# Graph attention over sorted edges, with residual and layer normalisation

A Trainium2 kernel in raw Bass, and a series of changes to it. Each change is traced through the code, then its result is given.

The kernel first projects `x` into the tables `xs_dram` and `xr_dram`, then walks over windows of 4096 edges, each split into 8 groups of 4 edge columns, with window data double-buffered by `b`. For each group TensorE transposes edges and one-hot rows into PSUM, ScalarE copies them to SBUF, and TensorE forms products in `ps_z` to which VectorE adds the sender rows that GPSIMD gathers. VectorE and ScalarE then compute the mish activation in `tbuf`, the logits, their segment maxima and the softmax weights; `messages` scales the rows and `sums` accumulates them per receiver in `ps_sum`. A last stage divides by the weight sum, adds the residual, normalises and stores 128 rows. The engines run as separate instruction streams ordered by counting semaphores, many of which rise by one per group, so that `at(w, g)` is the count after group `g` of window `w`; a second path handles unsorted edges.

## The inputs

The reference program's inputs, by name, type and shape:

~~~text
x: float32 [6250, 128]
src: int32 [206250]
dst: int32 [206250]
edge_attr_128: float32 [206250, 128]
L0_gnn_Ws_k: float32 [128, 4, 32]
L0_gnn_Ws_b: float32 [4, 32]
L0_gnn_Wr_k: float32 [128, 4, 32]
L0_gnn_Wr_b: float32 [4, 32]
L0_gnn_We_k: float32 [128, 4, 32]
L0_gnn_We_b: float32 [4, 32]
L0_gnn_attn_w: float32 [32, 1]
L0_gnn_attn_b: float32 [1]
~~~

## The kernel

This version passes the check below. Parts that the changes do not touch are left out, as marked.

~~~python
from contextlib import ExitStack
import concourse.bass as bass
from concourse import mybir
F32 = mybir.dt.float32
I32 = mybir.dt.int32
BF16 = mybir.dt.bfloat16
ALU = mybir.AluOpType
ACT = mybir.ActivationFunctionType
AX = mybir.AxisListType
P = 128
D = 128
H = 4
HD = D // H
T = 32
CAP = P * T
GT = 4
GROUPS = [(a, GT) for a in range(0, T, GT)]
NG = len(GROUPS)
ZC = D + H
NT = 4
GN = 125
FAR = 2.0 ** 100
TINY = 1e-30
EPS = 1e-5
PREP = 6
AHEAD = 4
SEG_A, SEG_B, SEG_C = 3, 3, 5
ENDS_READ = 2
SEG = SEG_A + SEG_B + SEG_C
FA = 9
FIN_READ = 5
FIN = FA + 1
MSG_NEXT = {4: [0, 1], 5: [2], 6: [3], 7: [4]}
MSG_LAST = {0: [5], 1: [6], 2: [7]}
SUM_NEXT = {5: [0], 6: [1], 7: [2, 3]}
SUM_LAST = {0: [4], 1: [5], 2: [6], 3: [7]}
NCONST = 3
NLATER = 10
VCONST = 12
IOTAS = 11
SEARCH = 3
FLAG = 3
X_LOADS = [(0, 4), (4, 12), (12, 24), (24, 36), (36, 50)]
TABLE_STORES = [(0, 16), (16, 32), (32, 44), (44, 50)]
XR_STORES = [(0, 28), (28, 50)]
ROW_PARTS = [(0, 112), (112, GN)]
LN2 = 0.6931471805599453
ZMAX = 20.0
def gat_kernel(nc, x, src, dst, edges, ws_k, ws_b, wr_k, wr_b, we_k, we_b, attn_w, attn_b, out):
    N = x.shape[0]
    E = edges.shape[0]
    W = -(-E // (CAP - 50))
    S = -(-E // W)
    M = CAP - S
    J = N // GN
    EP = E // GN
    assert N == J * GN and E == GN * EP and W % 2 == 1 and W > 6 and N > 2 * P
    assert X_LOADS[-1][1] == J and TABLE_STORES[-1][1] == J and XR_STORES[-1][1] == J
    BATCHES = [(a, min(GT, J - a)) for a in range(0, J, GT)]
    NB = len(BATCHES)
    ctx = ExitStack()
    with ctx:
        def sb(name, shape, dt=F32):
            return ctx.enter_context(nc.sbuf_tensor(name, shape, dt))
        def sem(name):
            return ctx.enter_context(nc.semaphore(name))
        xs_dram = nc.dram_tensor("xs_table", [N, D], F32).ap()
        xr_dram = nc.dram_tensor("xr_table", [N, D], F32).ap()
        max_dram = nc.dram_tensor("max_table", [N + GN, H], F32).ap()
        acc_dram = nc.dram_tensor("acc_table", [N + GN, ZC], F32).ap()
        z_dram = nc.dram_tensor("z_rows", [E, D], F32).ap()
        logit_dram = nc.dram_tensor("logit_rows", [E, H], F32).ap()
        edge_buf = sb("edge_buf", [P, 2, T, D])
        gath = sb("gath", [P, 2, T, D])
        Z = sb("Z", [P, 2, T * ZC])
# ... lines 76 to 90 left out
        far_ends = sb("far_ends", [P, 2, 2, H])
        logit = sb("logit", [P, 2, H, T])
        run_max = sb("run_max", [P, H, T])
        row_max = sb("row_max", [P, H, T])
        seg_max = sb("seg_max", [P, H, T])
        shifted = sb("shifted", [P, H, T])
        item_far = sb("item_far", [H, P, 2])
        item_val = sb("item_val", [H, P, 2])
        item_pen = sb("item_pen", [H, 2 * P + 1])
        item_run = sb("item_run", [H, 2 * P])
        item_max = sb("item_max", [H, 2 * P])
        ends_max = sb("ends_max", [P, 2, H, T])
        nat = sb("nat", [1, W + 1])
        prev = sb("prev", [1, W])
        bad = sb("bad", [1, 3 * W + 2])
        base_in = sb("base_in", [1, 2, W], I32)
        base_i = sb("base_i", [1, W], I32)
        base_row = sb("base_row", [1, W + 2])
        base_f = sb("base_f", [P, W + 2])
# ... lines 110 to 123 left out
        wr_sb = sb("wr_sb", [P, D])
        bias_in = sb("bias_in", [GN, 2, D])
        bias_s = sb("bias_s", [GN, D])
        bias_r = sb("bias_r", [GN, D])
        attn_in = sb("attn_in", [P, H, HD])
        attn_bias = sb("attn_bias", [P, 1])
        c_one = sb("c_one", [P, 1])
        c_ln2 = sb("c_ln2", [P, 1])
        c_eps = sb("c_eps", [P, 1])
        ones = sb("ones", [P, 1])
        x_in = sb("x_in", [P, 2, D])
        den = sb("den", [P, H])
        has = sb("has", [P, H])
        rden = sb("rden", [P, H])
        att = sb("att", [P, D])
        att2 = sb("att2", [P, D])
        rcv = sb("rcv", [P, D])
        y = sb("y", [P, D])
        stats = sb("stats", [P, 6])
        mv = sb("mv", [P, 2])
        lnv = sb("lnv", [P, 1])
        rstd = sb("rstd", [P, 1])
        y_out = sb("y_out", [P, 2, D])
        counts = sb("counts", [GN, 2])
        next_first = sb("next_first", [GN, 1], I32)
        flag_f = sb("flag_f", [1, 1])
# ... lines 150 to 154 left out
        flatZ = Z[:, :, :].rearrange("p b f -> p (b f)")
        x_all = flatZ[0:GN, 0:J * D].rearrange("p (j d) -> p j d", d=D)
        xr_stage = x_all
        dst_all = flatZ[0:GN, J * D:J * D + EP].bitcast(I32)
        flatOH = onehot[:, :, :].rearrange("p b f -> p (b f)")
        xs_stage = flatOH[0:GN, 0:J * D].rearrange("p (j d) -> p j d", d=D)
        fall = gath[0:GN, 1, :, :].rearrange("p t d -> p (t d)")[:, 0:EP - 1]
        def ps(name, shape):
            return ctx.enter_context(nc.psum_tensor(name, shape, F32))
        ps_edgeT = ps("ps_edgeT", [P, GT, P])
        ps_onehotT = ps("ps_onehotT", [P, GT, P])
        ps_z = [ps(f"ps_z{i}", [P, GT, D]) for i in range(2)]
        ps_ratio = ps("ps_ratio", [P, GT * D])
        ps_sum = ps("ps_sum", [P, 512])
        ps_dve = ps("ps_dve", [P, 512])
        attn_row = ps_dve[:, 0:D]
        local = ps_dve[:, D:D + 2 * T].rearrange("p (b t) -> p b t", t=T)
        weight = ps_dve[:, D + 2 * T:D + 2 * T + T * H].rearrange("p (t h) -> p t h", h=H)
        ps_ends = ps("ps_ends", [P, 512])
        def halves(ap):
            return ap.bitcast(BF16)[:, 1::2]
        s_const = sem("s_const")
        s_later = sem("s_later")
        s_xall = [sem(f"s_xall{i}") for i in range(len(X_LOADS))]
        s_dall = sem("s_dall")
        s_pool = sem("s_pool")
        s_vconst = sem("s_vconst")
        s_xT_ps = sem("s_xT_ps")
        s_xT = sem("s_xT")
        s_xs_ps = sem("s_xs_ps")
        s_xs = sem("s_xs")
# ... lines 186 to 245 left out
        past_max, past_w = sem("past_max"), sem("past_w")
        def at(w, g):
            return w * NG + g + 1
        def wait(eng, s, value):
            if not isinstance(value, int) or value > 0:
                eng.wait_ge(s, value)
        def wait_apart(eng, s, value, past):
            eng.wait_ge(s, value)
            eng.sem_inc(past, 1)
        def there(w):
            return not isinstance(w, int) or 0 <= w < W
        def after(w, b, g):
            return (w, b, g + 1) if g + 1 < NG else (w + 1, 1 - b, 0)
        def two_after(w, b, g):
            return after(*after(w, b, g))
        def before(w, b, g):
            return (w, b, g - 1) if g else (w - 1, 1 - b, NG - 1)
        def run(eng, window):
            window(0, 0, 0)
            window(1, 1, 0)
            with eng.Fori(1, W // 2) as i:
                window(i * 2, 0, i)
                window(i * 2 + 1, 1, i)
            window(W - 1, 0, W // 2)
            window(W, 1, W // 2)
            window(W + 1, 0, W // 2 + 1)
        GTILES = E // GN
# ... lines 273 to 290 left out
        g_src = src_i[0:GN, 0, 0:1]
        g_dst = dst_i[0:GN, 0, 0:1]
        g_den, g_has, g_rden = den[0:GN, :], has[0:GN, :], rden[0:GN, :]
        g_att, g_att2, g_rcv, g_y = att[0:GN, :], att2[0:GN, :], rcv[0:GN, :], y[0:GN, :]
        g_stats, g_mv, g_lnv, g_rstd = stats[0:GN, :], mv[0:GN, :], lnv[0:GN, :], rstd[0:GN, :]
        g_out = y_out[0:GN, 0, :]
        col = lambda a, n: g_small[:, a:a + n]
        g_dstf, g_self, g_trash, g_lead, g_first, g_move, g_moved = [col(c, 1) for c in range(7)]
        g_logit, g_max, g_tmax, g_newmax, g_shift, g_w, g_sum_w = [col(8 + H * c, H) for c in range(7)]
        p_edge = ps_edgeT[:, 0, 0:GN]
        p_z = ps_z[0][0:GN, 0, :]
        p_dst = ps_z[1][0:GN, 0, 0:GN]
        p_logit = ps_onehotT[0:GN, :, 0:GN]
        p_sum = ps_sum[0:GN, 0:ZC]
        KD = [21, 14, 10]
        KA = [5, 1, 2]
        KP = [3, 2, 0]
        def general(eng, path):
            eng.wait_ge(s_flag, FLAG)
            flag = eng.value_load(flag_i[0:1, 0:1], min_val=0, max_val=E)
            with eng.If(flag > 0):
                eng.wait_ge(s_sorted_done, 1)
                path(eng)
        def rows(table, i):
            return table[bass.ds(i * GN, GN), :]
        def general_sp(sp):
            past = lambda s, value: wait_apart(sp, s, value, past_sp)
            sp.wait_ge(g_made, 5)
            for w in range(J + 1):
                sp.dma_start(rows(max_dram, w), g_fill[:, 0:H]).then_inc(g_init, 16)
                sp.dma_start(rows(acc_dram, w), g_fill[:, H:H + ZC]).then_inc(g_init, 16)
            sp.wait_ge(g_init, 16 * (2 * J + 2))
            with sp.Fori(0, GTILES) as i:
# ... lines 324 to 336 left out
            with sp.Fori(0, J) as i:
# ... lines 338 to 342 left out
                past(g_store[2], i * 16 + 16)
        def general_pool(pool):
            past = lambda s, value: wait_apart(pool, s, value, past_pool)
            at_rows = lambda index: bass.IndirectOffsetOnAxis(ap=index, axis=0)
            nc.gpsimd.iota(g_iota[:, 0:1], pattern=[[0, 1]], base=GN, channel_multiplier=-1).then_inc(g_made, 1)
            nc.gpsimd.iota(g_iota[:, 1:2], pattern=[[0, 1]], base=N, channel_multiplier=1).then_inc(g_made, 1)
            nc.gpsimd.iota(g_down_i[:, :], pattern=[[-1, GN]], base=GN, channel_multiplier=0).then_inc(g_made, 1)
            pool.wait_ge(g_init, 16 * (2 * J + 2))
            with pool.Fori(0, GTILES) as i:
                for landed in g_load[0][1:]:
# ... lines 353 to 366 left out
        def general_pe(pe):
            unit = ident[0:GN, 0:GN]
            with pe.Fori(0, GTILES) as i:
                pe.wait_ge(g_load[0][0], i * 16 + 16)
                nc.tensor.transpose(p_edge, g_edge, unit).then_inc(g_pe[0], 1)
                pe.wait_ge(g_act[0], i * KA[0] + 1)
                nc.tensor.matmul(p_z, g_edgeT, we_sb[:, :], start=True, stop=True).then_inc(g_pe[0], 1)
                pe.wait_ge(g_dve[0], i * KD[0] + 11)
                nc.tensor.matmul(p_dst, g_dst_wide, unit, start=True, stop=True)
# ... lines 376 to 378 left out
            with pe.Fori(0, GTILES) as i:
                pe.wait_ge(g_dve[1], i * KD[1] + 2)
                nc.tensor.matmul(p_dst, g_dst_wide, unit, start=True, stop=True).then_inc(g_pe[1], 1)
                pe.wait_ge(g_dve[1], i * KD[1] + 13)
                nc.tensor.matmul(p_sum, g_same, g_msg, start=True, stop=True).then_inc(g_pe[1], 1)
        def general_act(act):
            with act.Fori(0, GTILES) as i:
                act.wait_ge(g_pe[0], i * KP[0] + 1)
                nc.scalar.copy(g_edgeT, p_edge).then_inc(g_act[0], 1)
                act.wait_ge(g_dve[0], i * KD[0] + 5)
                for k, (f, bias, scale) in enumerate(((ACT.Exp, 0.0, 1.0), (ACT.Square, c_one[0:GN, 0:1], 1.0),
                                                      (ACT.Ln, c_one[0:GN, 0:1], 1.0),
                                                      (ACT.Exp, c_ln2[0:GN, 0:1], -1.0))):
                    nc.scalar.activation(g_t, g_t, f, bias=bias, scale=scale).then_inc(g_act[0], 1)
                    act.wait_ge(g_act[0], i * KA[0] + 2 + k)
            with act.Fori(0, GTILES) as i:
                act.wait_ge(g_dve[1], i * KD[1] + 12)
                nc.scalar.activation(g_w, g_shift, ACT.Exp).then_inc(g_act[1], 1)
            with act.Fori(0, J) as i:
                act.wait_ge(g_dve[2], i * KD[2] + 9)
                nc.scalar.activation(g_lnv, mv[0:GN, 1:2], ACT.Ln, bias=c_eps[0:GN, 0:1]).then_inc(g_act[2], 1)
                act.wait_ge(g_act[2], i * KA[2] + 1)
                nc.scalar.activation(g_rstd, g_lnv, ACT.Exp, scale=-0.5).then_inc(g_act[2], 1)
        def general_dve(dve):
            V = nc.vector
            def stepper(c, i):
                done = [0]
                def step(instruction):
                    instruction.then_inc(g_dve[c], 1)
                    done[0] += 1
                    if done[0] < KD[c]:
                        wait_apart(dve, g_dve[c], i * KD[c] + done[0], past_dve)
                    return done[0]
                return step
            def widen_receivers(step):
                step(V.tensor_copy(g_dstf, g_dst))
                step(V.tensor_copy(g_dst_wide, g_dstf.to_broadcast([GN, GN])))
            def find_same(step):
                step(V.tensor_scalar(g_same, p_dst, g_dstf, None, ALU.is_equal))
                step(V.tensor_tensor(g_rank, g_same, g_down, ALU.mult))
                step(V.tensor_reduce(g_lead, g_rank, AX.X, ALU.max))
                step(V.tensor_tensor(g_first, g_lead, g_self, ALU.is_equal))
                step(V.tensor_tensor(g_move, g_dstf, g_trash, ALU.subtract))
                step(V.tensor_tensor(g_moved, g_move, g_first, ALU.mult))
                step(V.tensor_tensor(g_index[:, :], g_moved, g_trash, ALU.add))
            heads = lambda ap: ap.rearrange("p (h d) -> p h d", h=H)
            wide = lambda ap: ap.unsqueeze(2).to_broadcast([GN, H, HD])
            V.memset(g_fill[:, 0:H], -FAR).then_inc(g_made, 1)
            V.memset(g_fill[:, H:H + ZC], 0.0).then_inc(g_made, 1)
            dve.wait_ge(g_made, 5)
            V.tensor_copy(g_self, g_iota[:, 0:1]).then_inc(g_made, 1)
# ... lines 430 to 458 left out
            with dve.Fori(0, GTILES) as i:
# ... lines 460 to 470 left out
                dve.wait_ge(g_act[1], i * KA[1] + 1)
                V.tensor_copy(g_msg[:, D:ZC], g_w).then_inc(past_w, 1)
                wait_apart(dve, past_w, i + 1, past_dve)
                step(V.tensor_tensor(heads(g_msg[:, 0:D]), heads(g_z), wide(g_w), ALU.mult))
                dve.wait_ge(g_pe[1], i * KP[1] + 2)
                step(V.tensor_tensor(g_new, g_new, p_sum, ALU.add))
            with dve.Fori(0, J) as i:
# ... lines 478 to 480 left out
                step(V.tensor_scalar(g_den, g_acc[:, D:ZC], TINY, None, ALU.max))
                step(V.tensor_scalar(g_has, g_acc[:, D:ZC], 0.0, None, ALU.is_gt))
                step(V.reciprocal(g_rden, g_den))
                step(V.tensor_tensor(heads(g_att), heads(g_acc[:, 0:D]), wide(g_rden), ALU.mult))
                step(V.tensor_tensor(heads(g_rcv), heads(g_xr), wide(g_has), ALU.mult))
                step(V.tensor_tensor(g_att2, g_att, g_rcv, ALU.subtract))
                step(V.tensor_tensor(g_y, g_att2, g_x, ALU.add))
                step(V.bn_stats(g_stats, g_y))
                step(V.bn_aggr(g_mv, g_stats))
                dve.wait_ge(g_act[2], i * KA[2] + 2)
                step(V.tensor_scalar(g_out, g_y, mv[0:GN, 0:1], rstd[0:GN, 0:1], ALU.subtract, ALU.mult))
        xT_ps = [ps_edgeT, ps_onehotT]
        xs_ps = ps_z
        block = ctx.enter_context(nc.Block())
        @block.sync
        def _(sp):
            def load_edges(b, start):
                sp.dma_start(edge_buf[:, b, :, :],
                             edges[bass.ds(start, CAP), :].rearrange("(p t) d -> p t d", t=T))\
                    .then_inc(edge_landed[b], 16)
            def load_senders(b, start):
                sp.dma_start(src_i[:, b, :], src[bass.ds(start, CAP)].rearrange("(p t) -> p t", t=T))\
                    .then_inc(src_landed[b], 16)
            def next_senders(b, rounds, start):
                for g, (_, n) in enumerate(GROUPS):
                    sp.wait_ge(gath_landed[b][g], rounds * (16 * n))
                load_senders(b, start)
            def load_receiver_indices(b, start):
                sp.dma_start(dst_i[:, b, :], dst[bass.ds(start, CAP)].rearrange("(p t) -> p t", t=T))\
                    .then_inc(dst_landed[b], 16)
            def first_row(w):
                return sp.value_load(base_i[0:1, bass.ds(w, 1)], min_val=0, max_val=N - P)
            def load_receivers(b, row):
                sp.dma_start(xr_buf[:, b, :], xr_dram[bass.ds(row, P), :]).then_inc(xr_landed[b], 16)
            def load_own(b, row):
                sp.dma_start(xr_in[:, b, :], xr_dram[bass.ds(row, P), :]).then_inc(own_xr_landed[b], 16)
                sp.dma_start(x_in[:, b, :], x[bass.ds(row, P), :]).then_inc(x_landed[b], 16)
            def store(w, b, row):
                wait_apart(sp, fin, w * FIN + FIN, past_sp)
                wait_apart(sp, stored, w * 16 + 17, past_sp)
                sp.dma_start(out[bass.ds(row, P), :], y_out[:, b, :]).then_inc(stored, 16)
            def load(w, b, start):
                wait_apart(sp, edgeT_ps, at(w - 2, NG - 1), past_sp)
                load_edges(b, start)
                wait_apart(sp, z_ready, at(w - 2, NG - 1), past_sp)
                load_receivers(b, first_row(w))
                wait_apart(sp, prep, (w - 1) * PREP, past_sp)
                load_receiver_indices(b, start)
            def finish(w, b):
                store(w, b, first_row(w))
                load_own(b, first_row(w + 2))
            sp.sem_inc(stored, 17)
            xw = x.rearrange("(p j) d -> p j d", j=J)
            for c, (a, z) in enumerate(X_LOADS):
                for lo, hi in ROW_PARTS:
                    sp.dma_start(x_all[lo:hi, a:z, :], xw[lo:hi, a:z, :]).then_inc(s_xall[c], 16)
            load_edges(0, 0)
            def store_columns(table, stage, a, z, landed):
                tw = table.rearrange("(p j) d -> p j d", j=J)
                for lo, hi in ROW_PARTS:
                    sp.dma_start(tw[lo:hi, a:z, :], stage[lo:hi, a:z, :]).then_inc(landed, 16)
            for a, z in TABLE_STORES:
                sp.wait_ge(s_xs, -(-z // GT))
                store_columns(xs_dram, xs_stage, a, z, s_table)
            by_part = dst.rearrange("(p j) -> p j", j=EP)
            sp.dma_start(dst_all, by_part).then_inc(s_dall, 16)
            sp.dma_start(next_first[0:GN - 1, :], by_part[1:GN, 0:1], allow_slow_non_contiguous=True)\
                .then_inc(s_dall, 16)
            sp.dma_start(next_first[GN - 1:GN, :], by_part[GN - 1:GN, EP - 1:EP], allow_slow_non_contiguous=True)\
                .then_inc(s_dall, 16)
            for a, z in XR_STORES:
                sp.wait_ge(s_xs, NB + -(-z // GT))
                store_columns(xr_dram, xr_stage, a, z, s_xrtable)
            sp.wait_ge(s_xrtable, 16 * 2 * len(XR_STORES))
# ... lines 555 to 590 left out
        def _(pool):
            nc.gpsimd.memset(ident[:, :], 0.0).then_inc(s_pool, 1)
            pool.wait_ge(s_pool, 1)
            nc.gpsimd.affine_select(out=ident[:, :], in_=ident[:, :], compare_op=ALU.not_equal, fill=1.0,
                                    base=0, pattern=[[-1, P]], channel_multiplier=1).then_inc(s_pool, 1)
            nc.gpsimd.iota(iota_i[:, :], pattern=[[1, P]], base=0, channel_multiplier=0).then_inc(s_pool, 1)
            nc.gpsimd.iota(iota_pi[:, :], pattern=[[0, 1]], base=0, channel_multiplier=1).then_inc(s_pool, 1)
            def gathers(w, b):
                for g, (a, n) in enumerate(GROUPS):
                    if not isinstance(w, int) or at(w, g) > AHEAD:
                        wait_apart(pool, z_ready, at(w, g) - AHEAD, past_pool)
                    for t in range(a, a + n):
                        nc.gpsimd.indirect_dma_start(
                            gath[:, b, t, :], None, xs_dram,
                            bass.IndirectOffsetOnAxis(ap=src_i[:, b, t:t + 1], axis=0))\
                            .then_inc(gath_landed[b][g], 16)
            pool.wait_ge(s_table, 16 * 2 * len(TABLE_STORES))
            pool.wait_ge(src_landed[0], 16)
            gathers(0, 0)
            pool.wait_ge(s_search, SEARCH)
            pool.wait_ge(src_landed[1], 16)
            gathers(1, 1)
            with pool.Fori(1, W // 2) as i:
                for b in range(2):
                    pool.wait_ge(src_landed[b], i * 16 + 16)
                    gathers(i * 2 + b, b)
            pool.wait_ge(src_landed[0], (W // 2) * 16 + 16)
            gathers(W - 1, 0)
            general(pool, general_pool)
        @block.tensor
        def _(pe):
            def turn_x(i):
                a, n = BATCHES[i]
                for c, (lo, hi) in enumerate(X_LOADS):
                    if a < hi and lo < a + n:
                        pe.wait_ge(s_xall[c], 32)
                wait(pe, s_xT, i - 1)
                for j in range(n):
                    tr = nc.tensor.transpose(xT_ps[i % 2][:, j, 0:GN], x_all[:, a + j, :], ident[0:GN, 0:GN])
                tr.then_inc(s_xT_ps, 1)
            def times(i, done, weights):
                a, n = BATCHES[i]
                wait(pe, s_xs, done - 1)
                for j in range(n):
                    mm = nc.tensor.matmul(xs_ps[done % 2][0:GN, j, :], xT_all[:, a + j, :], weights[:, :],
                                          start=True, stop=True)
                mm.then_inc(s_xs_ps, 1)
# ... lines 638 to 652 left out
            def count_unsorted():
                pe.wait_ge(s_search, SEARCH)
                pe.wait_ge(base_ready, 1)
                nc.tensor.matmul(ps_ends[0:1, 64:66], ones[0:GN, 0:1], counts[:, :], start=True, stop=True)\
                    .then_inc(s_count, 1)
            def turn(w, b, k, g):
                a, n = GROUPS[g]
                if g == 0:
                    pe.wait_ge(edge_landed[b], k * 16 + 16)
                wait(pe, edgeT_ready, at(w, g) - 1)
                for j in range(n):
                    tr = nc.tensor.transpose(ps_edgeT[:, j, :], edge_buf[:, b, a + j, :], ident[:, :])
                tr.then_inc(edgeT_ps, 1)
                pe.wait_ge(onehot_ready, at(w, g))
                wait(pe, onehotT_ready, at(w, g) - 1)
                for j in range(n):
                    tr = nc.tensor.transpose(ps_onehotT[:, j, :].bitcast(BF16)[:, 0:P],
                                             halves(OHv[:, b, a + j, :]), ident_half[:, :])
                tr.then_inc(onehotT_ps, 1)
            def products(w, b, k, g):
                a, n = GROUPS[g]
                q = g % 2
                pe.wait_ge(edgeT_ready, at(w, g))
                pe.wait_ge(onehotT_ready, at(w, g))
                wait(pe, z_ready, at(w, g) - 2)
                if g == 0:
                    pe.wait_ge(xr_landed[b], k * 16 + 16)
                for j in range(n):
                    nc.tensor.matmul(ps_z[q][:, j, :], edgeT[:, q, j, :], we_sb[:, :], start=True, stop=False)
                    mm = nc.tensor.matmul(ps_z[q][:, j, :], onehotT[:, q, j, :], xr_buf[:, b, :],
                                          start=False, stop=True)
                mm.then_inc(z_ps, 1)
            def sums(w, b, g):
                a, n = GROUPS[g]
                if g == 0:
                    wait(pe, fin, (w - 1) * FIN + FIN_READ)
                pe.wait_ge(msg_ready, at(w, g))
                for t in range(a, a + n):
                    mm = nc.tensor.matmul(ps_sum[:, 0:ZC], OHv[:, b, t, :], Zv[:, b, t, :],
                                          start=(t == 0), stop=(t == T - 1))
                mm.then_inc(sum_ready, 1)
            def ends_to_row(w, b):
                pe.wait_ge(seg, w * SEG + SEG_A)
                for c, ends in enumerate((row_max[:, :, 0], row_max[:, :, T - 1],
                                          far_ends[:, b, 0, :], far_ends[:, b, 1, :])):
                    tr = nc.tensor.transpose(ps_ends[0:H, c * P:(c + 1) * P], ends, ident[:, :])
                tr.then_inc(ends_ps, 1)
            def maxima_back(w):
                wait_apart(pe, seg, w * SEG + SEG_A + SEG_B, past_pe)
                im = item_max[:, :].rearrange("h (p k) -> h k p", k=2)
                for c in range(2):
                    tr = nc.tensor.transpose(ps_ends[:, c * H:(c + 1) * H], im[:, c, :], ident[0:H, 0:H])
                tr.then_inc(back_ps, 1)
            def window(w, b, k):
                for g in range(NG):
# ... lines 708 to 732 left out
        def _(act):
            act.dma_start(ws_sb[:, :], ws_k.rearrange("f h d -> f (h d)")).then_inc(s_const, 16)
            one_row = lambda v: v.rearrange("(o h) d -> o (h d)", o=1).to_broadcast([GN, D])
            for k, bias in enumerate((ws_b, we_b)):
                act.dma_start(bias_in[:, k, :], one_row(bias)).then_inc(s_const, 16)
            nc.scalar.preload_act_table_set("natural_log_exp_and_others")
            act.dma_start(src_i[:, 0, :], src[0:CAP].rearrange("(p t) -> p t", t=T)).then_inc(src_landed[0], 16)
# ... lines 740 to 759 left out
            for i, (a, n) in enumerate(BATCHES):
                act.wait_ge(s_xT_ps, i + 1)
                nc.scalar.copy(xT_all[:, a:a + n, :], xT_ps[i % 2][:, 0:n, 0:GN]).then_inc(s_xT, 1)
            act.wait_ge(s_vconst, VCONST)
            def copy_edgeT(w, b, g):
                n = GROUPS[g][1]
                q = g % 2
                act.wait_ge(edgeT_ps, at(w, g))
                wait(act, z_ps, at(w, g) - 2)
                nc.scalar.copy(edgeT[:, q, 0:n, :], ps_edgeT[:, 0:n, :]).then_inc(edgeT_ready, 1)
            def copy_onehotT(w, b, g):
                n = GROUPS[g][1]
                q = g % 2
                act.wait_ge(onehotT_ps, at(w, g))
                wait(act, z_ps, at(w, g) - 2)
                nc.scalar.copy(onehotT[:, q, 0:n, :], ps_onehotT[:, 0:n, :].bitcast(BF16)[:, :, 0:P])\
                    .then_inc(onehotT_ready, 1)
            def ratio_step(w, g, k):
                tb = tbuf[:, g % NT, 0:GROUPS[g][1] * D]
                if k == 0:
                    act.wait_ge(clamped, at(w, g))
                    nc.scalar.activation(tb, tb, ACT.Exp).then_inc(exp_done, 1)
                elif k == 1:
                    act.wait_ge(exp_done, at(w, g))
                    nc.scalar.activation(tb, tb, ACT.Square, bias=c_one[:, 0:1]).then_inc(sq_done, 1)
                elif k == 2:
                    act.wait_ge(sq_done, at(w, g))
                    nc.scalar.activation(tb, tb, ACT.Ln, bias=c_one[:, 0:1]).then_inc(ln_done, 1)
                else:
                    act.wait_ge(ln_done, at(w, g))
                    wait(act, mish_ready, at(w, g) - 1)
                    nc.scalar.activation(ps_ratio[:, 0:GROUPS[g][1] * D], tb, ACT.Exp, bias=c_ln2[:, 0:1],
                                         scale=-1.0).then_inc(ratio_ready, 1)
            def items(w):
                act.wait_ge(ends_ps, w + 1)
                nc.scalar.copy(item_val[:, :, :].rearrange("h p k -> h k p"),
                               ps_ends[0:H, 0:2 * P].rearrange("h (k p) -> h k p", k=2)).then_inc(items_ready, 1)
                nc.scalar.copy(item_far[:, :, :].rearrange("h p k -> h k p"),
                               ps_ends[0:H, 2 * P:4 * P].rearrange("h (k p) -> h k p", k=2))\
                    .then_inc(items_ready, 1)
            def weights(w, b):
                act.wait_ge(seg, w * SEG + SEG)
                nc.scalar.activation(Zv[:, b, :, D:ZC].rearrange("p t h -> p h t"), shifted[:, :, :], ACT.Exp)\
                    .then_inc(w_ready, 1)
            def inverse_std(w):
                act.wait_ge(fin, w * FIN + FA)
                nc.scalar.activation(lnv[:, :], mv[:, 1:2], ACT.Ln, bias=c_eps[:, 0:1]).then_inc(rstd_step, 1)
                act.wait_ge(rstd_step, w * 2 + 1)
                nc.scalar.activation(rstd[:, :], lnv[:, :], ACT.Exp, scale=-0.5).then_inc(rstd_step, 1)
            def window(w, b, k):
                for g in range(NG):
# ... lines 811 to 834 left out
        def _(dve):
            nc.vector.memset(attn_cols[:, :], 0.0).then_inc(s_vconst, 1)
            nc.vector.memset(c_one[:, :], 1.0).then_inc(s_vconst, 1)
            nc.vector.memset(c_ln2[:, :], LN2).then_inc(s_vconst, 1)
            nc.vector.memset(c_eps[:, :], EPS).then_inc(s_vconst, 1)
            nc.vector.memset(ones[:, :], 1.0).then_inc(s_vconst, 1)
# ... lines 841 to 845 left out
            nc.vector.tensor_copy(iota_p[:, :], iota_pi[:, :]).then_inc(s_vconst, 1)
            nc.vector.tensor_copy(ident_half[:, :], ident[:, :]).then_inc(s_vconst, 1)
            def row_steps(part):
                if part == 0:
# ... lines 850 to 895 left out
            dve.wait_ge(s_base_ps, 1)
            nc.vector.tensor_copy(base_f[:, :], ps_ends[:, 0:W + 2]).then_inc(base_ready, 1)
            dve.wait_ge(base_ready, 1)
            def look_for_unsorted():
                dve.wait_ge(s_dall, 48)
                nc.vector.tensor_tensor(fall, dst_all[:, 1:EP], dst_all[:, 0:EP - 1], ALU.is_lt).then_inc(s_search, 1)
                nc.vector.tensor_tensor(counts[:, 1:2], next_first[:, :], dst_all[:, EP - 1:EP], ALU.is_lt)\
                    .then_inc(s_search, 1)
                dve.wait_ge(s_search, 1)
                nc.vector.tensor_reduce(counts[:, 0:1], fall, AX.X, ALU.add).then_inc(s_search, 1)
            def raise_flag():
                dve.wait_ge(s_count, 1)
                nc.vector.tensor_copy(bad[:, 3 * W:3 * W + 2], ps_ends[0:1, 64:66]).then_inc(s_flag, 1)
                dve.wait_ge(s_flag, 1)
                nc.vector.tensor_reduce(flag_f[:, :], bad[:, :], AX.X, ALU.add).then_inc(s_flag, 1)
                dve.wait_ge(s_flag, 2)
                nc.vector.tensor_copy(flag_i[:, :], flag_f[:, :]).then_inc(s_flag, 1)
            def last_rows():
                delta, start = base_f[:, W:W + 1], base_f[:, W + 1:W + 2]
                nc.vector.tensor_scalar(iota_d[:, :], iota_f[:, :], iota_p[:, 0:1], None, ALU.subtract)\
                    .then_inc(s_shift, 1)
                nc.vector.tensor_scalar(early[:, :], iota_f[:, :], start, None, ALU.is_lt).then_inc(s_shift, 1)
                nc.vector.tensor_scalar(own[:, :], iota_p[:, :], start, None, ALU.is_ge).then_inc(s_shift, 1)
                dve.wait_ge(s_shift, 2)
                nc.vector.scalar_tensor_tensor(out=shift[:, :], in0=iota_d[:, :], scalar=delta, in1=early[:, :],
                                               op0=ALU.is_equal, op1=ALU.mult).then_inc(s_shift, 1)
# ... lines 922 to 940 left out
            def one_hots(w, b, g):
                a, n = GROUPS[g]
                wait(dve, sum_ready, at(w - 2, g))
                dve.wait_ge(prep, w * PREP + 1)
                nc.vector.tensor_tensor(OHv[:, b, a:a + n, :],
                                        iota_f[:, :].unsqueeze(1).to_broadcast([P, n, P]),
                                        local[:, b, a:a + n].unsqueeze(2).to_broadcast([P, n, P]),
                                        ALU.is_equal).then_inc(onehot_ready, 1)
            def add_gathered(w, b, k, g):
                a, n = GROUPS[g]
                dve.wait_ge(z_ps, at(w, g))
                if g == 0 and not there(w - 1):
                    dve.wait_ge(s_xrtable, 16 * 2 * len(XR_STORES))
                dve.wait_ge(gath_landed[b][g], k * (16 * n) + 16 * n)
                nc.vector.tensor_tensor(Zv[:, b, a:a + n, 0:D], ps_z[g % 2][:, 0:n, :],
                                        gath[:, b, a:a + n, :], ALU.add).then_inc(z_ready, 1)
            def clamp(w, b, g):
                a, n = GROUPS[g]
                dve.wait_ge(z_ready, at(w, g))
                tb = tbuf[:, g % NT, 0:n * D].rearrange("p (t d) -> p t d", d=D)
                nc.vector.tensor_scalar(tb, Zv[:, b, a:a + n, 0:D], ZMAX, None, ALU.min).then_inc(clamped, 1)
            def mish(w, b, g):
                a, n = GROUPS[g]
                dve.wait_ge(ratio_ready, at(w, g))
                tb = tbuf[:, g % NT, 0:n * D].rearrange("p (t d) -> p t d", d=D)
                ratio = ps_ratio[:, 0:n * D].rearrange("p (t d) -> p t d", d=D)
                nc.vector.scalar_tensor_tensor(out=tb, in0=ratio, scalar=1.0, in1=Zv[:, b, a:a + n, 0:D],
                                               op0=ALU.subtract, op1=ALU.mult, reverse0=True)\
                    .then_inc(mish_ready, 1)
            def score(w, b, g):
                n = GROUPS[g][1]
                dve.wait_ge(mish_ready, at(w, g))
                tb = tbuf[:, g % NT, 0:n * D].rearrange("p (t d) -> p t d", d=D)
                row = attn_row.unsqueeze(1)
                nc.vector.tensor_tensor(tb, tb, row.to_broadcast([P, n, D]), ALU.mult).then_inc(scored, 1)
            def reduce_heads(w, b, g):
                a, n = GROUPS[g]
                dve.wait_ge(scored, at(w, g))
                tb = tbuf[:, g % NT, 0:n * D].rearrange("p (t h d) -> p t h d", h=H, d=HD)
                nc.vector.tensor_reduce(logit[:, b, :, a:a + n].rearrange("p h t -> p t h"), tb, AX.X, ALU.add)\
                    .then_inc(logit_ready, 1)
            def maxima_in_partitions(w, b):
                base = w * SEG
                lg = logit[:, b, :, :].rearrange("p h t -> p (h t)")
                run_ = run_max[:, :, :].rearrange("p h t -> p (h t)")
                row_ = row_max[:, :, :].rearrange("p h t -> p (h t)")
                dve.wait_ge(logit_ready, at(w, NG - 1))
                nc.vector.tensor_scalar(lg, lg, attn_bias[:, 0:1], None, ALU.add).then_inc(seg, 1)
                dve.wait_ge(seg, base + 1)
                nc.vector.tensor_tensor_scan(run_, pen[:, b, 0:H * T], lg, 0.0, ALU.add, ALU.max).then_inc(seg, 1)
                dve.wait_ge(seg, base + 2)
                nc.vector.tensor_tensor_scan(row_[:, ::-1], pen[:, b, 1:H * T + 1][:, ::-1], run_[:, ::-1], 0.0,
                                             ALU.add, ALU.max).then_inc(seg, 1)
            def maxima_over_partitions(w):
# ... lines 995 to 1004 left out
                nc.vector.tensor_tensor_scan(item_max[:, ::-1], item_pen[:, 1:2 * P + 1][:, ::-1],
                                             item_run[:, ::-1], 0.0, ALU.add, ALU.max).then_inc(seg, 1)
            def subtract_maxima(w, b, part):
                base = w * SEG + SEG_A + SEG_B
# ... lines 1009 to 1027 left out
            def weights_near(w, b):
                dve.wait_ge(w_ready, w + 1)
                nc.vector.tensor_copy(weight, Zv[:, b, :, D:ZC]).then_inc(w_near, 1)
            def messages(w, b, g):
                a, n = GROUPS[g]
                dve.wait_ge(w_near, w + 1)
                zz = Zv[:, b, a:a + n, 0:D].rearrange("p t (h d) -> p t h d", h=H)
                ww = weight[:, a:a + n, :].unsqueeze(3).to_broadcast([P, n, H, HD])
                nc.vector.tensor_tensor(zz, zz, ww, ALU.mult).then_inc(msg_ready, 1)
            def attended(w, b, k, part):
# ... lines 1038 to 1040 left out
                if part == 0:
                    dve.wait_ge(sum_ready, at(w, NG - 1))
                    nc.vector.tensor_scalar(den[:, :], ps_sum[:, D:ZC], TINY, None, ALU.max).then_inc(fin, 1)
                    nc.vector.tensor_scalar(has[:, :], ps_sum[:, D:ZC], 0.0, None, ALU.is_gt).then_inc(fin, 1)
                elif part == 1:
                    dve.wait_ge(fin, base + 2)
# ... lines 1047 to 1054 left out
            def moments(w, b, k, part):
                base = w * FIN
                if part == 0:
                    dve.wait_ge(fin, base + 5)
                    nc.vector.tensor_tensor(att2[:, :], att[:, :], rcv[:, :], ALU.subtract).then_inc(fin, 1)
                elif part == 1:
                    dve.wait_ge(x_landed[b], k * 16 + 16)
                    dve.wait_ge(fin, base + 6)
                    nc.vector.tensor_tensor(y[:, :], att2[:, :], x_in[:, b, :], ALU.add).then_inc(fin, 1)
                elif part == 2:
                    dve.wait_ge(fin, base + 7)
# ... lines 1066 to 1069 left out
            def normalise(w, b, k):
                dve.wait_ge(rstd_step, w * 2 + 2)
                if there(w - 2) and there(w + 1):
                    dve.wait_ge(stored, w * 16 + 1)
                if not there(w + 1):
                    last_normalise(b)
                    return
                nc.vector.tensor_scalar(y_out[:, b, :], y[:, :], mv[:, 0:1], rstd[:, 0:1], ALU.subtract, ALU.mult)\
                    .then_inc(fin, 1)
            def last_normalise(b):
                dve.wait_ge(stored, (W - 1) * 16 + 1)
                nc.vector.tensor_scalar(att[:, :], y[:, :], mv[:, 0:1], rstd[:, 0:1], ALU.subtract, ALU.mult)\
                    .then_inc(moved_ps, 1)
                dve.wait_ge(moved_ps, 2)
                nc.vector.scalar_tensor_tensor(out=y_out[:, b, :], in0=att[:, :], scalar=own[:, 0:1],
                                               in1=ps_z[0][:, 0, :], op0=ALU.mult, op1=ALU.add).then_inc(fin, 1)
            def aside(w, b, k, g, part):
                if g == 3 and there(w - 1):
                    subtract_maxima(w - 1, 1 - b, part)
                if g == 4 and there(w - 2):
                    attended(w - 2, b, k - 1, part)
                if g == 5 and there(w - 2):
                    moments(w - 2, b, k - 1, part)
                if (g, part) in ((4, 3), (6, 2)) and there(w + 1) and there(w):
                    prepare(w + 1, 1 - b, k + b if b else k, 1 if g == 4 else 2)
            def all_messages(w, b, g):
                for m in MSG_NEXT.get(g, []) if there(w - 1) else []:
                    messages(w - 1, 1 - b, m)
                for m in MSG_LAST.get(g, []) if there(w - 2) else []:
                    messages(w - 2, b, m)
# ... lines 1100 to 1141 left out
_INS = ["x", "src", "dst", "edge_attr_128", "L0_gnn_Ws_k", "L0_gnn_Ws_b", "L0_gnn_Wr_k", "L0_gnn_Wr_b",
        "L0_gnn_We_k", "L0_gnn_We_b", "L0_gnn_attn_w", "L0_gnn_attn_b"]
def kernel(**inputs):
# ... lines 1145 to 1150 left out
    for name in _INS:
        a = _np.ascontiguousarray(inputs[name])
        arrays[f"in_{name}_dram"] = a
        args.append(nc.dram_tensor(f"in_{name}_dram", a.shape, _mybir.dt.from_np(a.dtype), kind="ExternalInput").ap())
    shape = tuple(inputs["x"].shape)
    args.append(nc.dram_tensor("out_0_dram", shape, _mybir.dt.float32, kind="ExternalOutput").ap())
# ... lines 1157 to 1160 left out
~~~

## The check

Each version is built for the chip and then run in the instruction-level simulator with its race detector on. The run must end, and the outputs must be finite and agree with the reference within bounds. A version can fail by a data race (a PSUM bank conflict among them), a semaphore race, a deadlock, NaN or inf, wrong values, a read of memory that it has not written, or a refusal by the build. The simulator fills memory that was never written with NaN and refuses most reads of bytes that still belong to an earlier tile.

## Change 1, to the kernel above

~~~diff
--- before.py
+++ after.py
@@ -161,10 +161,9 @@
         fall = gath[0:GN, 1, :, :].rearrange("p t d -> p (t d)")[:, 0:EP - 1]
         def ps(name, shape):
             return ctx.enter_context(nc.psum_tensor(name, shape, F32))
-        ps_edgeT = ps("ps_edgeT", [P, GT, P])
+        ps_edgeT = [ps(f"ps_edgeT{i}", [P, GT, P]) for i in range(2)]
         ps_onehotT = ps("ps_onehotT", [P, GT, P])
         ps_z = [ps(f"ps_z{i}", [P, GT, D]) for i in range(2)]
-        ps_ratio = ps("ps_ratio", [P, GT * D])
         ps_sum = ps("ps_sum", [P, 512])
         ps_dve = ps("ps_dve", [P, 512])
         attn_row = ps_dve[:, 0:D]
@@ -297,7 +296,7 @@
         col = lambda a, n: g_small[:, a:a + n]
         g_dstf, g_self, g_trash, g_lead, g_first, g_move, g_moved = [col(c, 1) for c in range(7)]
         g_logit, g_max, g_tmax, g_newmax, g_shift, g_w, g_sum_w = [col(8 + H * c, H) for c in range(7)]
-        p_edge = ps_edgeT[:, 0, 0:GN]
+        p_edge = ps_edgeT[0][:, 0, 0:GN]
         p_z = ps_z[0][0:GN, 0, :]
         p_dst = ps_z[1][0:GN, 0, 0:GN]
         p_logit = ps_onehotT[0:GN, :, 0:GN]
@@ -489,7 +488,7 @@
                 step(V.bn_aggr(g_mv, g_stats))
                 dve.wait_ge(g_act[2], i * KA[2] + 2)
                 step(V.tensor_scalar(g_out, g_y, mv[0:GN, 0:1], rstd[0:GN, 0:1], ALU.subtract, ALU.mult))
-        xT_ps = [ps_edgeT, ps_onehotT]
+        xT_ps = ps_edgeT
         xs_ps = ps_z
         block = ctx.enter_context(nc.Block())
         @block.sync
@@ -659,9 +658,9 @@
                 a, n = GROUPS[g]
                 if g == 0:
                     pe.wait_ge(edge_landed[b], k * 16 + 16)
-                wait(pe, edgeT_ready, at(w, g) - 1)
+                wait(pe, edgeT_ready, at(w, g) - 2)
                 for j in range(n):
-                    tr = nc.tensor.transpose(ps_edgeT[:, j, :], edge_buf[:, b, a + j, :], ident[:, :])
+                    tr = nc.tensor.transpose(ps_edgeT[g % 2][:, j, :], edge_buf[:, b, a + j, :], ident[:, :])
                 tr.then_inc(edgeT_ps, 1)
                 pe.wait_ge(onehot_ready, at(w, g))
                 wait(pe, onehotT_ready, at(w, g) - 1)
@@ -766,7 +765,7 @@
                 q = g % 2
                 act.wait_ge(edgeT_ps, at(w, g))
                 wait(act, z_ps, at(w, g) - 2)
-                nc.scalar.copy(edgeT[:, q, 0:n, :], ps_edgeT[:, 0:n, :]).then_inc(edgeT_ready, 1)
+                nc.scalar.copy(edgeT[:, q, 0:n, :], ps_edgeT[q][:, 0:n, :]).then_inc(edgeT_ready, 1)
             def copy_onehotT(w, b, g):
                 n = GROUPS[g][1]
                 q = g % 2
@@ -787,9 +786,7 @@
                     nc.scalar.activation(tb, tb, ACT.Ln, bias=c_one[:, 0:1]).then_inc(ln_done, 1)
                 else:
                     act.wait_ge(ln_done, at(w, g))
-                    wait(act, mish_ready, at(w, g) - 1)
-                    nc.scalar.activation(ps_ratio[:, 0:GROUPS[g][1] * D], tb, ACT.Exp, bias=c_ln2[:, 0:1],
-                                         scale=-1.0).then_inc(ratio_ready, 1)
+                    nc.scalar.activation(tb, tb, ACT.Exp, bias=c_ln2[:, 0:1], scale=-1.0).then_inc(ratio_ready, 1)
             def items(w):
                 act.wait_ge(ends_ps, w + 1)
                 nc.scalar.copy(item_val[:, :, :].rearrange("h p k -> h k p"),
@@ -963,8 +960,7 @@
                 a, n = GROUPS[g]
                 dve.wait_ge(ratio_ready, at(w, g))
                 tb = tbuf[:, g % NT, 0:n * D].rearrange("p (t d) -> p t d", d=D)
-                ratio = ps_ratio[:, 0:n * D].rearrange("p (t d) -> p t d", d=D)
-                nc.vector.scalar_tensor_tensor(out=tb, in0=ratio, scalar=1.0, in1=Zv[:, b, a:a + n, 0:D],
+                nc.vector.scalar_tensor_tensor(out=tb, in0=tb, scalar=1.0, in1=Zv[:, b, a:a + n, 0:D],
                                                op0=ALU.subtract, op1=ALU.mult, reverse0=True)\
                     .then_inc(mish_ready, 1)
             def score(w, b, g):
~~~

The change gives `ps_edgeT` a second PSUM buffer, drops `ps_ratio`, and lets the last step of `ratio_step` and `mish` work in place in `tbuf`. Two things are to be checked: whether `edgeT_ready` at `at(w, g) - 2` guarantees that `copy_edgeT` has emptied the buffer `turn` writes, and whether `tbuf` is safe without the `mish_ready` wait.

`copy_edgeT` raises `edgeT_ready` once per group and reads `ps_edgeT[q]` with `q = g % 2`. `NG` is 8, so the parity also alternates from group 7 of one window to group 0 of the next. With n = `at(w, g)`, the buffer last held group n - 2. ScalarE's queue is strict FIFO (the Trainium skill, "PSUM — Partial Sum Buffer"), so a count of n - 2 covers that copy. Copy n - 1 may still run, but on the other buffer; each takes 4 × 128 × 4 = 2048 bytes, one bank. PSUM comes to 2 + 1 + 2 + 1 + 1 + 1 = 8 banks. `xT_ps` now names the same two buffers; `turn_x` writes batch i after `s_xT` at i - 1, which covers batch i - 2. Batch 12, the last, sits in the buffer of the first `turn` as it did before, so the order that the kernel already needs there covers batch 11 in the other buffer too.

The steps of `ratio_step` wait in turn on `clamped`, `exp_done`, `sq_done` and `ln_done`, all on slot `g % NT`. The last raises `ratio_ready`, and `mish` waits for it before it reads and rewrites the slot element by element. The dropped `mish_ready` wait kept group n - 1's read of the single `ps_ratio` ahead of the next write. Group n - 1 uses another of the four slots, so nothing is left for that wait to guard.

Verdict: it passes the check.

Result: the version passed the check.

## Change 2, on top of change 1

~~~diff
--- before.py
+++ after.py
@@ -164,8 +164,9 @@
         ps_edgeT = [ps(f"ps_edgeT{i}", [P, GT, P]) for i in range(2)]
         ps_onehotT = ps("ps_onehotT", [P, GT, P])
         ps_z = [ps(f"ps_z{i}", [P, GT, D]) for i in range(2)]
+        ps_ratio = ps("ps_ratio", [P, GT * D])
         ps_sum = ps("ps_sum", [P, 512])
-        ps_dve = ps("ps_dve", [P, 512])
+        ps_dve = ps_sum[:, ZC:512]
         attn_row = ps_dve[:, 0:D]
         local = ps_dve[:, D:D + 2 * T].rearrange("p (b t) -> p b t", t=T)
         weight = ps_dve[:, D + 2 * T:D + 2 * T + T * H].rearrange("p (t h) -> p t h", h=H)
~~~

The change brings back a `ps_ratio` buffer and makes `ps_dve` the columns of `ps_sum` from `ZC` on. Two things are to be checked: whether the matmuls of `sums` never access the `ps_sum` bank while another engine accesses `attn_row`, `local` or `weight`, and whether those three fit in the remaining columns and keep their data when `start=True` clears the bank's written-bits.

`sums` writes `ps_sum[:, 0:ZC]` on all 128 partitions after `pe.wait_ge(msg_ready, at(w, g))`. `ps_sum` is 512 × 4 = 2048 bytes, one bank, and `weight` now starts at its column 132 + 128 + 64 = 324. `MSG_NEXT` begins with `4: [0, 1]`, so VectorE issues `messages` for group 0 and directly after it for group 1.

Group 0's message raises `msg_ready` to 1. That is all `sums` needs for group 0 of window 0, so its first matmul can start while group 1's message still reads `weight[:, 4:8]`; that message's own increment, to 2, is first asked for by `sums` for group 1. By the Trainium skill, "PSUM — Partial Sum Buffer", a TensorE write and a VectorE read in one bank and quadrant collide even at disjoint columns. Later reads of `attn_row` in `score` can have the same fault; group 1's message stands first after the increment.

The three views need 128 + 64 + 128 = 320 columns of the 380 left. By the same page a start clears written-bits and no data, so they fit and keep their values. The unordered bank access is the race.

Verdict: it fails with a data race.

Result: the version failed with a data race.

~~~text
PsumBankConflict: PSUM bank conflict (core 0): PE WRITE(ps_sum) and the earlier DVE READ(ps_sum) both use PSUM bank 6, partitions 0-31, and nothing orders them: the earlier instruction is DVE instruction #163 and engine PE is only synchronized with DVE instructions through #162. Two engines may not access one 2048-byte PSUM bank within the same 32-partition quadrant at the same time, reads included and whether or not their bytes overlap (here partitions 0-127 on DVE and 0-127 on PE): the bank is one single-ported RAM per partition and the hardware does not arbitrate. On trn2 the NEFF runs to completion and NRT reports TRAINIUM_NC_ERROR_TYPE_PSUM_COLLISION (NRT_EXEC_COMPLETED_WITH_ERR, code 1004), a colliding read can return corrupted data and a colliding Activation or DVE write is mostly dropped; measured for every pairing of a PE write, an Activation read or write and a DVE read or write in one block, clean across quadrants and across banks. Order the two with a semaphore wait, or put them on different banks. (neuron-cc's scheduler fences such pairs, in a pass concourse does not run; Tile serializes the accesses to each PSUM bank.)
[cut]
~~~

## Change 3, to the kernel above

~~~diff
--- before.py
+++ after.py
@@ -534,7 +534,6 @@
             for c, (a, z) in enumerate(X_LOADS):
                 for lo, hi in ROW_PARTS:
                     sp.dma_start(x_all[lo:hi, a:z, :], xw[lo:hi, a:z, :]).then_inc(s_xall[c], 16)
-            load_edges(0, 0)
             def store_columns(table, stage, a, z, landed):
                 tw = table.rearrange("(p j) d -> p j d", j=J)
                 for lo, hi in ROW_PARTS:
@@ -542,6 +541,8 @@
             for a, z in TABLE_STORES:
                 sp.wait_ge(s_xs, -(-z // GT))
                 store_columns(xs_dram, xs_stage, a, z, s_table)
+                if a == 0:
+                    load_edges(0, 0)
             by_part = dst.rearrange("(p j) -> p j", j=EP)
             sp.dma_start(dst_all, by_part).then_inc(s_dall, 16)
             sp.dma_start(next_first[0:GN - 1, :], by_part[1:GN, 0:1], allow_slow_non_contiguous=True)\
@@ -598,7 +599,7 @@
             def gathers(w, b):
                 for g, (a, n) in enumerate(GROUPS):
                     if not isinstance(w, int) or at(w, g) > AHEAD:
-                        wait_apart(pool, z_ready, at(w, g) - AHEAD, past_pool)
+                        wait_apart(pool, z_ps, at(w, g) - AHEAD, past_pool)
                     for t in range(a, a + n):
                         nc.gpsimd.indirect_dma_start(
                             gath[:, b, t, :], None, xs_dram,
~~~

The change issues `load_edges(0, 0)` after the first table store and makes `gathers` wait on `z_ps` where it waited on `z_ready`. Two things are to be checked: whether `z_ps` at `at(w, g) - AHEAD` implies that `add_gathered` has finished reading the slice of `gath` being refilled, and whether nothing needed for the first `s_xs` wait depends on `edge_landed[0]`.

Let n = `at(w, g)`. `gath` has two buffers of 8 groups, so the slice that `gathers` refills last held group n - 16. `add_gathered` reads it and raises `z_ready`, once per group. `z_ps` rises with the last matmul of `products`, whose matmuls start only after `wait(pe, z_ready, at(w, g) - 2)`. A `z_ps` of n - 4 thus means that group n - 4 passed a wait for `z_ready` at n - 6, which is ten groups beyond the add that must be finished. No circle arises: `add_gathered` itself waits for `z_ps` at `at(w, g)`, so `z_ps` reaches n - 4 before `z_ready` does, and the new wait ends no later than the old one.

SP issues all `x_all` loads, waits for `s_xs` at 4, issues the first table store and then `load_edges(0, 0)`. `turn_x` waits on `s_xall` and `s_xT`, the ScalarE copy on `s_xT_ps`, and `times` on `s_xs` itself; none of them names `edge_landed`. The waiter on it is `turn`, a step of the windows, which asks for 16 at `k` = 0. `if a == 0` holds in one trip, so exactly one DMA supplies those 16.

Verdict: it passes the check.

Result: the version passed the check.
